# A change to a kernel

A Trainium2 kernel in raw Bass. Each change is traced through the code before it is run; then its result is given, and at the end why.

## The inputs

The reference program's inputs, by name, type and shape:

~~~text
x: float32 [2, 1024, 256]
cond_1024: float32 [2, 256]
L0_cond_gate_w: float32 [768, 4]
L0_cond_gate_b: float32 [4]
L0_cond_time_w: float32 [256, 8]
L0_cond_time_b: float32 [8]
L0_cond_ew1: float32 [4, 256, 1024]
L0_cond_eb1: float32 [4, 1024]
L0_cond_ew2: float32 [4, 1024, 256]
L0_cond_eb2: float32 [4, 256]
L0_cond_sw1: float32 [256, 1024]
L0_cond_sb1: float32 [1024]
L0_cond_sw2: float32 [1024, 256]
L0_cond_sb2: float32 [256]
L1_cond_W_z: float32 [256, 256]
L1_cond_U_z: float32 [256, 256]
L1_cond_C_z: float32 [256, 256]
L1_cond_b_z: float32 [256]
L1_cond_W_r: float32 [256, 256]
L1_cond_U_r: float32 [256, 256]
L1_cond_C_r: float32 [256, 256]
L1_cond_b_r: float32 [256]
L1_cond_W: float32 [256, 256]
L1_cond_U: float32 [256, 256]
L1_cond_C: float32 [256, 256]
L1_cond_b: float32 [256]
~~~

## The kernel

This version passes the check below. Parts that the changes do not touch are left out, as marked.

~~~python
from contextlib import ExitStack
import numpy as np
import concourse.bass as bass
from concourse import mybir
ALU = mybir.AluOpType
ACT = mybir.ActivationFunctionType
AX = mybir.AxisListType
F32 = mybir.dt.float32
F16 = mybir.dt.float16
BF16 = mybir.dt.bfloat16
I32 = mybir.dt.int32
P = 128
GATES = 3
R, Z, C = range(GATES)
STEPS = 16
GAIN = 2.0 ** 12
FP16_MAX = 65504.0
ROUND = 2 * STEPS
LEAD = 9
FILL = 40
def moe_gru_kernel(nc, x, cond, gate_w, gate_b, time_w, time_b, ew1, eb1, ew2, eb2, sw1, sb1, sw2, sb2,
                   w_z, u_z, c_z, b_z, w_r, u_r, c_r, b_r, w_h, u_h, c_h, b_h, branch_mask, out):
    B, T, D = x.shape
    E, _, H = ew1.shape
    BR = E + 1
    KC = D // P
    TC = P
    CH = T // TC
    COLS = TC * B
    HALF = COLS // 2
    BODIES = TC // STEPS
    HT = H // P
    SC = STEPS * B
    ST = KC * B
    THIRD = T // 3
# ... lines 36 to 40 left out
    UP, DOWN = "up", "down"
# ... lines 42 to 46 left out
    FFN_UNITS = {}
    for t in range(STEPS):
        for window in range(2):
# ... lines 50 to 52 left out
    GELU_STEPS = {t + window: e for (t, window), some in FFN_UNITS.items()
# ... lines 54 to 56 left out
    TAIL_PRODUCTS = {w: (p,) for w, p in zip(windows, products)}
    pieces = [(g, m, b) for g in range(GATES) for m in range(KC) for b in range(B)]
    TAIL_PIECES = {t: [] for t in (6, 7, 8, 9, 10, 11, 12, 13)}
# ... lines 60 to 62 left out
    ROWS = ROW_COND + B * KC
    ctx = ExitStack()
    with ctx:
        def sb(name, shape, dt=F32):
            return ctx.enter_context(nc.sbuf_tensor(name, shape, dt))
        def pb(name):
            return ctx.enter_context(nc.psum_tensor(name, [P, 512], F32))
        def sem(name):
            return ctx.enter_context(nc.semaphore(name))
# ... lines 72 to 94 left out
        h_hist = sb("h_hist", [P, ROUND, 2 * ST])
# ... lines 96 to 99 left out
        ident16 = sb("ident16", [P, P], BF16)
# ... lines 101 to 119 left out
        before = sb("before", [B, E, E])
        rank = sb("rank", [B, E])
        picked = sb("picked", [B, BR])
        spread = sb("spread", [B, BR, B])
        p_parts = sb("p_parts", [P, 2, KC, FILL], F16)
        h_parts = sb("h_parts", [P, 2, FILL // B, 2 * ST], F16)
        HI, LO = range(2)
        tanh_out = sb("tanh_out", [P, 2, ST])
        cand = sb("cand", [P, 2 * ST])
        blend = sb("blend", [P, 2 * ST])
        st = sb("st", [P, 2, ST])
        body_mark = sb("body_mark", [P, 1])
        PP, HH = range(2)
        gate_ps = [pb("r_ps"), pb("z_ps"), pb("c_ps")]
        up_ps = [pb("up0_ps"), pb("up1_ps")]
        y_ps = pb("y_ps")
        xp_ps = [pb("xp0_ps"), pb("xp1_ps")]
        rows_ps = xp_ps[1]
        h_now = h_hist[:, :, :].rearrange("p s (e two) -> p s e two", two=2)[:, :, :, 1]
        c_now = cand[:, :].rearrange("p (e two) -> p e two", two=2)[:, :, 1]
        blend_v = blend[:, :].rearrange("p (e two) -> p e two", two=2)
        gain = lambda g: 2.0 * GAIN if g == C else GAIN
        gate_v = [g[:, 0:KC * SC].rearrange("p (m s b) -> p m s b", m=KC, b=B) for g in gate_ps]
# ... lines 143 to 188 left out
        preact = sem("preact")
        act_done = sem("act_done")
        part_ready = sem("part_ready")
        state = sem("state")
# ... lines 193 to 195 left out
        turned = sem("turned")
        turned_copied = sem("turned_copied")
        out_written = sem("out_written")
        PARTS_STEP, STATE_STEP = 4, 5
        block = ctx.enter_context(nc.Block())
        def scale_tile(engine, c, e, half=None):
            at, width = (0, COLS) if half is None else (half * HALF, HALF)
            cols = hidden[:, e % 2, at:at + width]
            if e in (1, 2):
                w = gate_scale[:, e - 1, bass.ds(c * COLS + at, width)]
            else:
                cols = cols.rearrange("p (t b) -> p t b", b=B)
                w = expert_w[:, e, :].unsqueeze(1).broadcast_to([P, width // B, B])
            engine.tensor_tensor(cols, cols, w, ALU.mult).then_inc(scaled, 2 if half is None else 1)
        @block.sync
        def _(sp):
            for i in range(CH // 2):
                for b in range(B):
                    sp.dma_start(x_rows[:, 2 * i:2 * i + 2, b, :],
                                 x[b, 2 * i * P:(2 * i + 2) * P, :].rearrange("(c p) d -> p c d", p=P)
                                 ).then_inc(x_in[i], 16)
            sp.sem_inc(up_done, BR)
            sp.sem_inc(down_done, BR)
            sp.sem_inc(out_written, 2 * 16)
            def load_tile(c, j):
                units = c * (BODIES * BR) + j * BR
                for e in range(BR):
                    w1 = ew1[e, :, :] if e < E else sw1
                    w2 = ew2[e, :, :] if e < E else sw2
                    sp.wait_ge(up_done, units + (e + 1))
                    sp.dma_start(up_w[:, e, :, :],
                                 w1.rearrange("(k p) n -> p k n", p=P)[:, :, bass.ds(j * P, P)]
                                 ).then_inc(up_in[e], 16)
                    sp.wait_ge(down_done, units + (e + 1))
                    sp.dma_start(down_w[:, e, :], w2[bass.ds(j * P, P), :]).then_inc(down_in[e], 16)
            def store_body(n):
                sp.wait_ge(turned_copied, n + 2)
                for b in range(B):
                    sp.dma_start(out[b, bass.ds(n * STEPS, STEPS), :], out_rows[b:SC:B, :]
                                 ).then_inc(out_written, 16)
            lag = LEAD + 2
            for g in range(GATES):
                sp.dma_start(cf[:, g, :, :], c_in[g].rearrange("(k p) n -> p k n", p=P)).then_inc(cond_mats_in, 16)
            load_tile(0, 0)
            for g in range(GATES):
                for to, source in ((uf, u_in[g]), (wx, w_in[g])):
                    sp.dma_start(to[:, g, :, :], source.rearrange("(k p) n -> p k n", p=P)).then_inc(mats_in, 16)
            with sp.Fori(1, BODIES) as j:
                load_tile(0, j)
            assert lag // BODIES == 1
            with sp.Fori(0, lag % BODIES) as j:
                load_tile(lag // BODIES, j)
            with sp.Fori(lag % BODIES, BODIES) as j:
                load_tile(lag // BODIES, j)
                store_body(j + (lag // BODIES * BODIES - lag))
            with sp.Fori(lag // BODIES + 1, CH) as c:
                with sp.Fori(0, BODIES) as j:
                    load_tile(c, j)
                    store_body(c * BODIES + j - lag)
            with sp.Fori(CH * BODIES - lag, CH * BODIES) as n:
                store_body(n)
            sp.wait_ge(out_written, (CH * BODIES + 1) * 2 * 16)
# ... lines 258 to 272 left out
            def wait_apart(semaphore, value):
                pool.wait_ge(semaphore, value)
                pool.sem_inc(pool_passed, 1)
# ... lines 276 to 291 left out
            def add_body(c, j, first):
                n = c * BODIES + j
                wait_apart(body_h, n + 1)
                for k in range(KC):
                    pool.tensor_scalar(h_true[:, k, :].rearrange("p (s b) -> p s b", b=B),
                                       h_now[:, first:first + STEPS, k * B:(k + 1) * B],
                                       h_unscale[:, :], None, ALU.mult).then_inc(h_unscaled, 1)
                wait_apart(h_unscaled, KC * (n + 3))
                wait_apart(turned, n + 1)
                pool.tensor_tensor(out_feat[:, :, :], h_true[:, :, :],
                                   feat[:, :, bass.ds(c * COLS + j * SC, SC)], ALU.add
                                   ).then_inc(body_added, 1)
            def scale_tiles(c, j):
                for e in range(E):
                    wait_apart(gelu_done, (c * BODIES + j) * (2 * BR) + (2 * e + 3))
                    scale_tile(pool, c, e)
# ... lines 308 to 325 left out
            def body(c, j, first, ffn):
                split(c, j + 1)
                if ffn:
                    scale_tiles(c + 1, j + 1)
                add_body(c, j, first)
            def bodies(c, ffn):
                with pool.Fori(0, BODIES - 2, 2) as j:
                    body(c, j, 0, ffn)
                    body(c, j + 1, STEPS, ffn)
                body(c, BODIES - 2, 0, ffn)
# ... lines 336 to 346 left out
        def _(act):
# ... lines 348 to 375 left out
            def bias1(c, j):
                act.wait_ge(gelu_done, (c * BODIES + j) * (2 * BR) + 1)
                act.sem_inc(act_passed, 1)
                src = small_cols[:, 0:BR * HT].rearrange("p (e t) -> p e t", e=BR)
                act.activation(bias1_now[:, :].unsqueeze(2), src[:, :, bass.ds(j, 1)], ACT.Identity
                               ).then_inc(bias1_ready, 1)
            def gelu_ready(c, j, e):
                units = (c * BODIES + j) * BR
                if e == 0:
                    act.wait_ge(bias1_ready, c * BODIES + j + 1)
                act.wait_ge(up_done, units + (BR + e + 1))
                if e != 1:
                    act.wait_ge(down_done, units + (BR if e == 0 else BR + e - 1))
            def gelu(e, half=None):
                cols = slice(0, COLS) if half is None else slice(half * HALF, (half + 1) * HALF)
                act.activation(hidden[:, e % 2, cols], up_ps[e % 2][:, cols], ACT.Gelu_apprx_tanh,
                               bias=bias1_now[:, e:e + 1]).then_inc(gelu_done, 2 if half is None else 1)
            def gate_tanh(t, g, first):
                act.wait_ge(preact, (first + t) * GATES + g + 1)
                act.activation((c_now if g == C else tanh_out[:, g, :]).rearrange("p (m b) -> p m b", b=B),
                               gate_v[g][:, :, t, :], ACT.Tanh,
                               scale=0.5 / GAIN).then_inc(act_done, 1)
            def input_part(c, g, m, b):
                if m == 0 and b == 0:
                    act.wait_ge(xp_done, c * GATES + (g + 1))
                    if g == 0:
                        act.wait_ge(split_ready, c * BODIES + 1)
                act.activation(
                    xpart[:, g * KC + m, :].rearrange("p (t b) -> p t b", b=B)[:, :, b],
                    xp_ps[g % 2][:, m * COLS:(m + 1) * COLS].rearrange("p (t b) -> p t b", b=B)[:, :, b],
                    ACT.Identity, bias=gate_bias[:, g, m, b:b + 1], scale=gain(g)).then_inc(xp_ready, 1)
            def copy_rows(n):
                act.wait_ge(out_written, n * (2 * 16))
                act.wait_ge(turned, n + 1)
                act.activation(out_rows[:, :], rows_ps[0:SC, 0:D], ACT.Copy).then_inc(turned_copied, 1)
            def gru_body(c, j, first, ffn=None, tail=None):
                for t in range(STEPS):
                    for g in range(GATES):
                        gate_tanh(t, g, first)
                    if ffn and t == 0:
                        bias1(*ffn)
                    if ffn and t in GELU_STEPS:
                        gelu_ready(*ffn, GELU_STEPS[t])
                        gelu(GELU_STEPS[t])
                    if t == 5:
                        copy_rows(c * BODIES + j)
                    if tail is not None:
                        for piece in TAIL_PIECES.get(t, ()):
                            input_part(tail, *piece)
                if first > 0:
                    act.drain()
                    act.sem_inc(preact, -ROUND * GATES)
            def feed_forward(c, j):
                bias1(c, j)
                for e in range(BR):
                    gelu_ready(c, j, e)
                    for half in range(2):
                        gelu(e, half)
            feed_forward(0, 0)
            with act.Fori(1, BODIES) as j:
                feed_forward(0, j)
            act.wait_ge(gbias_made, 1)
            for pieces in TAIL_PIECES.values():
                for piece in pieces:
                    input_part(0, *piece)
            feed_forward(1, 0)
            with act.Fori(0, CH - 2) as c:
                with act.Fori(0, BODIES - 2, 2) as j:
                    gru_body(c, j, 0, ffn=(c + 1, j + 1))
                    gru_body(c, j + 1, STEPS, ffn=(c + 1, j + 2))
                gru_body(c, BODIES - 2, 0, ffn=(c + 1, BODIES - 1))
                gru_body(c, BODIES - 1, STEPS, ffn=(c + 2, 0), tail=c + 1)
            with act.Fori(0, BODIES - 2, 2) as j:
                gru_body(CH - 2, j, 0, ffn=(CH - 1, j + 1))
                gru_body(CH - 2, j + 1, STEPS, ffn=(CH - 1, j + 2))
            gru_body(CH - 2, BODIES - 2, 0, ffn=(CH - 1, BODIES - 1))
            gru_body(CH - 2, BODIES - 1, STEPS, tail=CH - 1)
            with act.Fori(0, BODIES, 2) as j:
                gru_body(CH - 1, j, 0)
                gru_body(CH - 1, j + 1, STEPS)
            copy_rows(CH * BODIES)
        @block.vector
        def _(dve):
            chain = [0]
            def link(ins):
                chain[0] += 1
                ins.then_inc(setup_chain, 1)
                dve.wait_ge(setup_chain, chain[0])
            dve.memset(before[:, :, :], 0.0)
            dve.memset(p_parts[:, :, :, :], 0.0)
            dve.memset(h_parts[:, :, :, :], 0.0).then_inc(part_ready, PARTS_STEP)
            dve.memset(h_hist[:, :, :], 0.0)
            dve.sem_inc(h_unscaled, 2 * KC)
            dve.memset(cand[:, :], 0.0)
            dve.memset(blend[:, :], 0.0)
            link(dve.memset(picked[:, :], 1.0))
            dve.memset(st[:, :, :], 0.0).then_inc(state, STATE_STEP)
            for e in range(1, E):
                dve.memset(before[:, e, 0:e], 1.0)
            link(dve.memset(gate_scale[:, :, :], 0.0))
            def make_rows(lo, hi):
                return dve.tensor_tensor(
                    branch_rows[:, lo * B:hi * B].rearrange("e (t b) -> e t b", b=B),
                    mask_rows[:, lo:hi].unsqueeze(2).broadcast_to([BR, hi - lo, B]),
                    branch_w[:, :].unsqueeze(1).broadcast_to([BR, hi - lo, B]), ALU.mult)
# ... lines 481 to 565 left out
            def residual(c, quarter):
                if quarter == 0:
                    dve.wait_ge(down_done, (c + 1) * (BODIES * BR) + BR)
                k, half = divmod(quarter, 2)
                here = feat[:, k, bass.ds(c * COLS + half * HALF, HALF)]
                at = k * COLS + half * HALF
                dve.tensor_tensor(here, y_ps[:, at:at + HALF], here, ALU.add).then_inc(feat_ready, 1)
            def gru_body(c, j, first, ffn=None, tail=None):
                n = c * BODIES + j
                for t in range(STEPS):
                    gate0 = (first + t) * GATES
                    s0 = (first + t + 1) * STATE_STEP
                    sq = lambda ap: ap.rearrange("p (m b) -> p m b", b=B)
                    tr, tz = sq(tanh_out[:, R, :]), tanh_out[:, Z, :]
                    prev = sq(h_now[:, (first + t - 1) % ROUND, :])
                    p = lambda i: p_parts[:, i, :, 0:B]
                    dve.wait_ge(act_done, gate0 + 1)
                    dve.wait_ge(state, s0 - 1)
                    dve.scalar_tensor_tensor(p(HI), tr, 1.0, prev, ALU.add, ALU.mult).then_inc(part_ready, 1)
                    dve.scalar_tensor_tensor(sq(st[:, PP, :]), tr, 1.0, prev, ALU.add, ALU.mult).then_inc(state, 1)
                    dve.wait_ge(state, s0 + 1)
                    dve.tensor_tensor(p(LO), sq(st[:, PP, :]), p(HI), ALU.subtract).then_inc(part_ready, 1)
                    dve.wait_ge(act_done, gate0 + 2)
                    dve.tensor_scalar(blend_v[:, :, 0], tz, 1.0, half_s[:, :], ALU.add, ALU.mult).then_inc(state, 1)
                    dve.scalar_tensor_tensor(blend_v[:, :, 1], tz, 1.0, st[:, HH, :], ALU.subtract, ALU.mult
                                             ).then_inc(state, 1)
                    dve.wait_ge(act_done, gate0 + 3)
                    dve.wait_ge(state, s0 + 3)
                    if t == 0:
                        dve.wait_ge(h_unscaled, KC * (n + 1))
                    dve.tensor_tensor_scan(h_parts[:, HI, 0, :], cand[:, :], blend[:, :], 0.0, ALU.mult, ALU.add
                                           ).then_inc(part_ready, 1)
                    dve.tensor_tensor_scan(h_hist[:, first + t, :], cand[:, :], blend[:, :], 0.0, ALU.mult, ALU.add
                                           ).then_inc(state, 1)
                    dve.wait_ge(state, s0 + 4)
                    dve.tensor_tensor(h_parts[:, LO, 0, :], h_hist[:, first + t, :], h_parts[:, HI, 0, :],
                                      ALU.subtract).then_inc(part_ready, 1)
                    dve.tensor_scalar(st[:, HH, :], h_now[:, first + t, :], -0.5, None, ALU.mult).then_inc(state, 1)
                    if t == STEPS - 1:
                        dve.memset(body_mark[:, :], 0.0).then_inc(body_h, 1)
                    if tail is not None:
                        for quarter in ((0,), (1,), (2, 3))[t] if t < 3 else ():
                            residual(tail, quarter)
                if first > 0:
                    dve.drain()
                    dve.sem_inc(act_done, -ROUND * GATES)
                    dve.sem_inc(state, -ROUND * STATE_STEP)
            def feed_forward(c, j):
                for e in range(E):
                    for half in range(2):
                        dve.wait_ge(gelu_done, (c * BODIES + j) * (2 * BR) + (2 * e + half + 2))
                        scale_tile(dve, c, e, half)
            with dve.Fori(0, BODIES) as j:
                feed_forward(0, j)
            for quarter in range(4):
                residual(0, quarter)
            make_rows(TC, T).then_inc(rows_made, 1)
            feed_forward(1, 0)
            with dve.Fori(0, CH - 2) as c:
                with dve.Fori(0, BODIES - 2, 2) as j:
                    gru_body(c, j, 0, ffn=(c + 1, j + 1))
                    gru_body(c, j + 1, STEPS, ffn=(c + 1, j + 2))
                gru_body(c, BODIES - 2, 0, ffn=(c + 1, BODIES - 1))
                gru_body(c, BODIES - 1, STEPS, ffn=(c + 2, 0), tail=c + 1)
            with dve.Fori(0, BODIES - 2, 2) as j:
                gru_body(CH - 2, j, 0, ffn=(CH - 1, j + 1))
                gru_body(CH - 2, j + 1, STEPS, ffn=(CH - 1, j + 2))
            gru_body(CH - 2, BODIES - 2, 0, ffn=(CH - 1, BODIES - 1))
            gru_body(CH - 2, BODIES - 1, STEPS, tail=CH - 1)
            with dve.Fori(0, BODIES, 2) as j:
                gru_body(CH - 1, j, 0)
                gru_body(CH - 1, j + 1, STEPS)
        @block.tensor
        def _(pe):
            mm = pe.matmul
# ... lines 641 to 689 left out
            def output_bias(c):
                for m in range(KC):
                    mm(y_ps[:, m * COLS:(m + 1) * COLS], bias2_rows[:, m * P:(m + 1) * P],
                       branch_rows[:, bass.ds(c * COLS, COLS)],
                       start=(m == 0), stop=False, skip_group_check=True)
            def chunk_columns(c):
                flat = feat[:, :, :].rearrange("p k n -> p (k n)")
                cols = {}
                for k in range(KC):
                    for half in range(2):
                        at = k * (T * B) + half * HALF + c * COLS
                        at = at if isinstance(at, int) else pe.snap(at)
                        cols[k, half] = flat[:, bass.ds(at, HALF)]
                        if half == 0:
                            cols[k, None] = flat[:, bass.ds(at, COLS)]
                return cols
            def up_ready(c, j, e):
                n = c * BODIES + j
                pe.wait_ge(up_in[e], (n + 1) * 16)
                if e != 1:
                    pe.wait_ge(gelu_done, n * (2 * BR) + (1 if e == 0 else 2 * e - 1))
            def up(cols, e, k, half=None):
                at, width = (0, COLS) if half is None else (half * HALF, HALF)
                last = mm(up_ps[e % 2][:, at:at + width], up_w[:, e, k, :],
                          cols[k, half],
                          start=(k == 0 and at == 0), stop=(k == KC - 1), skip_group_check=True)
                if k == KC - 1 and half != 0:
                    last.then_inc(up_done, 1)
            def down_ready(c, j, e):
                n = c * BODIES + j
                pe.wait_ge(down_in[e], (n + 1) * 16)
                if e < E:
                    pe.wait_ge(scaled, n * (2 * E) + (2 * e + 2))
                else:
                    pe.wait_ge(gelu_done, (n + 1) * (2 * BR) + 1)
            def down(e, m, half=None):
                at, width = (0, COLS) if half is None else (half * HALF, HALF)
                last = mm(y_ps[:, m * COLS + at:m * COLS + at + width], down_w[:, e, m * P:(m + 1) * P],
                          hidden[:, e % 2, at:at + width],
                          start=False, stop=(m == KC - 1), skip_group_check=True)
                if m == KC - 1 and half != 0:
                    last.then_inc(down_done, 1)
            def gate_input(c, cols, g, m, k):
                if m == 0 and k == 0:
                    if g == 0:
                        pe.wait_ge(feat_ready, (c + 1) * 4)
                    else:
                        pe.wait_ge(xp_ready, c * (GATES * KC * B) + (g - 1) * (KC * B) + 1)
                last = mm(xp_ps[g % 2][:, m * COLS:(m + 1) * COLS], wx[:, g, k, m * P:(m + 1) * P],
                          cols[k, None], start=(m == 0 and k == 0),
                          stop=(k == KC - 1), skip_group_check=True)
                if m == KC - 1 and k == KC - 1:
                    last.then_inc(xp_done, 1)
            def turn_body(n):
                pe.wait_ge(body_added, n + 1)
                for k in range(KC):
                    last = pe.transpose(rows_ps[0:SC, k * P:(k + 1) * P], out_feat[:, k, :], ident[:, :])
                last.then_inc(turned, 1)
            def inject(g, last_of_body):
                for i in range(3):
                    last = mm(gate_ps[g][:, 0:KC * SC], ident16[:, :],
                              xsplit[:, i, g * KC:(g + 1) * KC, :].rearrange("p k n -> p (k n)"),
                              start=(i == 0), stop=(i == 2), skip_group_check=True)
                if last_of_body:
                    last.then_inc(injected, 1)
            def recur(g, t, part, i, weights, stop=False):
                for m in range(KC):
                    for k in range(KC):
                        moving = (p_parts[:, i, k, :] if part is p_parts else
                                  h_parts[:, i, :, (2 * k) * B + 1:(2 * k + 2) * B:2])
                        for at, w in enumerate(weights):
                            last = mm(gate_ps[g][:, m * SC + t * B:m * SC + t * B + FILL],
                                      w[:, g, k, m * P:(m + 1) * P], moving, start=False,
                                      stop=stop and k == KC - 1 and at == len(weights) - 1,
                                      skip_group_check=True)
                return last
            BOTH, HIGH = (u_high, u_mid), (u_high,)
            def gap_work(c, j, t, window, cols, ffn, tail, tail_cols):
                if t == 1 and window == 1:
                    turn_body(c * BODIES + j)
                if tail is not None and t == 3 and window == 0 and ffn:
                    pe.wait_ge(feat_ready, (tail + 1) * 4)
                    output_bias(tail + 1)
                if ffn:
                    if t == 0 and window == 0:
                        up_ready(*ffn, 0)
                    for kind, e, unit in FFN_UNITS[t, window]:
                        if kind == UP:
                            up(cols, e, unit % 2, unit // 2)
                        else:
                            down(e, unit % 2, unit // 2)
                    for kind, e, unit in FFN_UNITS.get((t + window, 1 - window), ()):
                        if unit == 0:
                            (up_ready if kind == UP else down_ready)(*ffn, e)
                if tail is not None:
                    for product in TAIL_PRODUCTS.get((t, window), ()):
                        gate_input(tail, tail_cols, *product)
            def gru_body(c, j, first, cols, ffn=None, tail=None, tail_cols=None, last=False):
                n = c * BODIES + j
                for t in range(STEPS):
                    before_n = (first + t) * PARTS_STEP
                    pe.wait_ge(part_ready, before_n + 3)
                    recur(R, t, h_parts, HI, BOTH)
                    pe.wait_ge(part_ready, before_n + 4)
                    recur(R, t, h_parts, LO, HIGH, stop=True).then_inc(preact, 1)
                    if t == 0:
                        inject(Z, False)
                        inject(C, True)
                    recur(Z, t, h_parts, HI, BOTH)
                    recur(Z, t, h_parts, LO, HIGH, stop=True).then_inc(preact, 1)
                    gap_work(c, j, t, 0, cols, ffn, tail, tail_cols)
                    pe.wait_ge(part_ready, before_n + 5)
                    recur(C, t, p_parts, HI, BOTH)
                    pe.wait_ge(part_ready, before_n + 6)
                    recur(C, t, p_parts, LO, HIGH, stop=True).then_inc(preact, 1)
                    gap_work(c, j, t, 1, cols, ffn, tail, tail_cols)
                    if t == STEPS - 1 and not last:
                        pe.wait_ge(split_ready, n + 3)
                        inject(R, False)
                if first > 0 and not last:
                    pe.drain()
                    pe.sem_inc(part_ready, -ROUND * PARTS_STEP)
            def feed_forward(c, j, cols):
                for e in range(BR + 1):
                    if e < BR:
                        up_ready(c, j, e)
                        for k in range(KC):
                            up(cols, e, k)
                    if e > 0:
                        down_ready(c, j, e - 1)
                        for m in range(KC):
                            down(e - 1, m)
            pe.wait_ge(scales_made, 1)
            output_bias(0)
            with pe.Fori(0, BODIES) as j:
                feed_forward(0, j, chunk_columns(0))
            pe.wait_ge(feat_ready, 4)
            pe.wait_ge(mats_in, 16 * 2 * GATES)
# ... lines 828 to 834 left out
            pe.wait_ge(gbias_made, 1)
            pe.wait_ge(split_ready, 2)
            inject(R, False)
            with pe.Fori(0, CH - 2) as c:
                cols = chunk_columns(c + 1)
                with pe.Fori(0, BODIES - 2, 2) as j:
                    gru_body(c, j, 0, cols, ffn=(c + 1, j + 1))
                    gru_body(c, j + 1, STEPS, cols, ffn=(c + 1, j + 2))
                gru_body(c, BODIES - 2, 0, cols, ffn=(c + 1, BODIES - 1))
                gru_body(c, BODIES - 1, STEPS, chunk_columns(c + 2), ffn=(c + 2, 0), tail=c + 1, tail_cols=cols)
            cols = chunk_columns(CH - 1)
            with pe.Fori(0, BODIES - 2, 2) as j:
                gru_body(CH - 2, j, 0, cols, ffn=(CH - 1, j + 1))
                gru_body(CH - 2, j + 1, STEPS, cols, ffn=(CH - 1, j + 2))
            gru_body(CH - 2, BODIES - 2, 0, cols, ffn=(CH - 1, BODIES - 1))
            gru_body(CH - 2, BODIES - 1, STEPS, None, tail=CH - 1, tail_cols=cols)
            with pe.Fori(0, BODIES - 2, 2) as j:
                gru_body(CH - 1, j, 0, None)
                gru_body(CH - 1, j + 1, STEPS, None)
            gru_body(CH - 1, BODIES - 2, 0, None)
            gru_body(CH - 1, BODIES - 1, STEPS, None, last=True)
            turn_body(CH * BODIES)
_INS = ['x', 'cond_1024', 'L0_cond_gate_w', 'L0_cond_gate_b', 'L0_cond_time_w', 'L0_cond_time_b',
        'L0_cond_ew1', 'L0_cond_eb1', 'L0_cond_ew2', 'L0_cond_eb2', 'L0_cond_sw1', 'L0_cond_sb1',
# ... lines 859 to 861 left out
def kernel(**inputs):
# ... lines 863 to 872 left out
    args = [nc.dram_tensor(name, a.shape, mybir.dt.from_np(a.dtype), kind="ExternalInput").ap()
            for name, a in arrays.items()]
    out = nc.dram_tensor("out", (b, t, d), F32, kind="ExternalOutput").ap()
# ... lines 876 to 879 left out
~~~

## The check

Each version is built for the chip and then run in the instruction-level simulator with its race detector on. The run must end, and the outputs must be finite and agree with the reference within bounds. A version can fail by a data race, a semaphore race, a deadlock, NaN or inf, wrong values, a read of memory that it has not written, or a refusal by the build. The simulator fills memory that was never written with NaN and refuses most reads of bytes that still belong to an earlier tile.

## Change 1, to the kernel above

~~~diff
--- before.py
+++ after.py
@@ -18,6 +18,8 @@
 ROUND = 2 * STEPS
 LEAD = 9
 FILL = 40
+H_FILL = 20
+IDLE_FILL = (256, 512)
 def moe_gru_kernel(nc, x, cond, gate_w, gate_b, time_w, time_b, ew1, eb1, ew2, eb2, sw1, sb1, sw2, sb2,
                    w_z, u_z, c_z, b_z, w_r, u_r, c_r, b_r, w_h, u_h, c_h, b_h, branch_mask, out):
     B, T, D = x.shape
@@ -122,21 +124,25 @@
         picked = sb("picked", [B, BR])
         spread = sb("spread", [B, BR, B])
         p_parts = sb("p_parts", [P, 2, KC, FILL], F16)
+        keep_warm = sb("keep_warm", [P, max(IDLE_FILL)], BF16)
         h_parts = sb("h_parts", [P, 2, FILL // B, 2 * ST], F16)
         HI, LO = range(2)
-        tanh_out = sb("tanh_out", [P, 2, ST])
-        cand = sb("cand", [P, 2 * ST])
         blend = sb("blend", [P, 2 * ST])
-        st = sb("st", [P, 2, ST])
+        half_h = sb("half_h", [P, ST])
         body_mark = sb("body_mark", [P, 1])
-        PP, HH = range(2)
         gate_ps = [pb("r_ps"), pb("z_ps"), pb("c_ps")]
         up_ps = [pb("up0_ps"), pb("up1_ps")]
         y_ps = pb("y_ps")
         xp_ps = [pb("xp0_ps"), pb("xp1_ps")]
         rows_ps = xp_ps[1]
+        AT = 256
+        tanh_r, tanh_z = gate_ps[R][:, AT:AT + ST], gate_ps[Z][:, AT:AT + ST]
+        cand = gate_ps[C][:, AT:AT + 2 * ST]
+        product = gate_ps[R][:, AT + ST:AT + 2 * ST]
+        h_fresh = gate_ps[C][:, AT + 2 * ST:AT + 4 * ST]
         h_now = h_hist[:, :, :].rearrange("p s (e two) -> p s e two", two=2)[:, :, :, 1]
-        c_now = cand[:, :].rearrange("p (e two) -> p e two", two=2)[:, :, 1]
+        h_fresh_v = h_fresh.rearrange("p (e two) -> p e two", two=2)[:, :, 1]
+        c_now = cand.rearrange("p (e two) -> p e two", two=2)[:, :, 1]
         blend_v = blend[:, :].rearrange("p (e two) -> p e two", two=2)
         gain = lambda g: 2.0 * GAIN if g == C else GAIN
         gate_v = [g[:, 0:KC * SC].rearrange("p (m s b) -> p m s b", m=KC, b=B) for g in gate_ps]
@@ -196,8 +202,14 @@
         turned = sem("turned")
         turned_copied = sem("turned_copied")
         out_written = sem("out_written")
-        PARTS_STEP, STATE_STEP = 4, 5
+        PARTS_STEP, STATE_STEP = 4, 6
         block = ctx.enter_context(nc.Block())
+        def ffn_tile(n):
+            tile = n + BODIES + 1
+            return divmod(tile, BODIES) if tile < CH * BODIES else None
+        def tail_chunk(n):
+            c, j = divmod(n, BODIES)
+            return c + 1 if j == BODIES - 1 and c < CH - 1 else None
         def scale_tile(engine, c, e, half=None):
             at, width = (0, COLS) if half is None else (half * HALF, HALF)
             cols = hidden[:, e % 2, at:at + width]
@@ -392,7 +404,7 @@
                                bias=bias1_now[:, e:e + 1]).then_inc(gelu_done, 2 if half is None else 1)
             def gate_tanh(t, g, first):
                 act.wait_ge(preact, (first + t) * GATES + g + 1)
-                act.activation((c_now if g == C else tanh_out[:, g, :]).rearrange("p (m b) -> p m b", b=B),
+                act.activation((c_now, tanh_r, tanh_z)[(g + 1) % GATES].rearrange("p (m b) -> p m b", b=B),
                                gate_v[g][:, :, t, :], ACT.Tanh,
                                scale=0.5 / GAIN).then_inc(act_done, 1)
             def input_part(c, g, m, b):
@@ -408,23 +420,20 @@
                 act.wait_ge(out_written, n * (2 * 16))
                 act.wait_ge(turned, n + 1)
                 act.activation(out_rows[:, :], rows_ps[0:SC, 0:D], ACT.Copy).then_inc(turned_copied, 1)
-            def gru_body(c, j, first, ffn=None, tail=None):
+            def gru_body(n, ffn, tail):
                 for t in range(STEPS):
                     for g in range(GATES):
-                        gate_tanh(t, g, first)
+                        gate_tanh(t, g, n * STEPS)
                     if ffn and t == 0:
                         bias1(*ffn)
                     if ffn and t in GELU_STEPS:
                         gelu_ready(*ffn, GELU_STEPS[t])
                         gelu(GELU_STEPS[t])
                     if t == 5:
-                        copy_rows(c * BODIES + j)
+                        copy_rows(n)
                     if tail is not None:
                         for piece in TAIL_PIECES.get(t, ()):
                             input_part(tail, *piece)
-                if first > 0:
-                    act.drain()
-                    act.sem_inc(preact, -ROUND * GATES)
             def feed_forward(c, j):
                 bias1(c, j)
                 for e in range(BR):
@@ -432,27 +441,15 @@
                     for half in range(2):
                         gelu(e, half)
             feed_forward(0, 0)
-            with act.Fori(1, BODIES) as j:
+            for j in range(1, BODIES):
                 feed_forward(0, j)
             act.wait_ge(gbias_made, 1)
             for pieces in TAIL_PIECES.values():
                 for piece in pieces:
                     input_part(0, *piece)
             feed_forward(1, 0)
-            with act.Fori(0, CH - 2) as c:
-                with act.Fori(0, BODIES - 2, 2) as j:
-                    gru_body(c, j, 0, ffn=(c + 1, j + 1))
-                    gru_body(c, j + 1, STEPS, ffn=(c + 1, j + 2))
-                gru_body(c, BODIES - 2, 0, ffn=(c + 1, BODIES - 1))
-                gru_body(c, BODIES - 1, STEPS, ffn=(c + 2, 0), tail=c + 1)
-            with act.Fori(0, BODIES - 2, 2) as j:
-                gru_body(CH - 2, j, 0, ffn=(CH - 1, j + 1))
-                gru_body(CH - 2, j + 1, STEPS, ffn=(CH - 1, j + 2))
-            gru_body(CH - 2, BODIES - 2, 0, ffn=(CH - 1, BODIES - 1))
-            gru_body(CH - 2, BODIES - 1, STEPS, tail=CH - 1)
-            with act.Fori(0, BODIES, 2) as j:
-                gru_body(CH - 1, j, 0)
-                gru_body(CH - 1, j + 1, STEPS)
+            for n in range(CH * BODIES):
+                gru_body(n, ffn_tile(n), tail_chunk(n))
             copy_rows(CH * BODIES)
         @block.vector
         def _(dve):
@@ -462,14 +459,15 @@
                 ins.then_inc(setup_chain, 1)
                 dve.wait_ge(setup_chain, chain[0])
             dve.memset(before[:, :, :], 0.0)
+            dve.memset(keep_warm[:, :], 1.0)
             dve.memset(p_parts[:, :, :, :], 0.0)
             dve.memset(h_parts[:, :, :, :], 0.0).then_inc(part_ready, PARTS_STEP)
             dve.memset(h_hist[:, :, :], 0.0)
             dve.sem_inc(h_unscaled, 2 * KC)
-            dve.memset(cand[:, :], 0.0)
+            dve.memset(cand, 0.0)
             dve.memset(blend[:, :], 0.0)
             link(dve.memset(picked[:, :], 1.0))
-            dve.memset(st[:, :, :], 0.0).then_inc(state, STATE_STEP)
+            dve.memset(half_h[:, :], 0.0).then_inc(state, STATE_STEP)
             for e in range(1, E):
                 dve.memset(before[:, e, 0:e], 1.0)
             link(dve.memset(gate_scale[:, :, :], 0.0))
@@ -570,71 +568,57 @@
                 here = feat[:, k, bass.ds(c * COLS + half * HALF, HALF)]
                 at = k * COLS + half * HALF
                 dve.tensor_tensor(here, y_ps[:, at:at + HALF], here, ALU.add).then_inc(feat_ready, 1)
-            def gru_body(c, j, first, ffn=None, tail=None):
-                n = c * BODIES + j
+            def gru_body(n, tail):
+                first = n * STEPS
                 for t in range(STEPS):
                     gate0 = (first + t) * GATES
                     s0 = (first + t + 1) * STATE_STEP
                     sq = lambda ap: ap.rearrange("p (m b) -> p m b", b=B)
-                    tr, tz = sq(tanh_out[:, R, :]), tanh_out[:, Z, :]
+                    tr, tz = sq(tanh_r), tanh_z
                     prev = sq(h_now[:, (first + t - 1) % ROUND, :])
                     p = lambda i: p_parts[:, i, :, 0:B]
                     dve.wait_ge(act_done, gate0 + 1)
                     dve.wait_ge(state, s0 - 1)
                     dve.scalar_tensor_tensor(p(HI), tr, 1.0, prev, ALU.add, ALU.mult).then_inc(part_ready, 1)
-                    dve.scalar_tensor_tensor(sq(st[:, PP, :]), tr, 1.0, prev, ALU.add, ALU.mult).then_inc(state, 1)
+                    dve.scalar_tensor_tensor(sq(product), tr, 1.0, prev, ALU.add, ALU.mult).then_inc(state, 1)
                     dve.wait_ge(state, s0 + 1)
-                    dve.tensor_tensor(p(LO), sq(st[:, PP, :]), p(HI), ALU.subtract).then_inc(part_ready, 1)
+                    dve.tensor_tensor(p(LO), sq(product), p(HI), ALU.subtract).then_inc(part_ready, 1)
                     dve.wait_ge(act_done, gate0 + 2)
                     dve.tensor_scalar(blend_v[:, :, 0], tz, 1.0, half_s[:, :], ALU.add, ALU.mult).then_inc(state, 1)
-                    dve.scalar_tensor_tensor(blend_v[:, :, 1], tz, 1.0, st[:, HH, :], ALU.subtract, ALU.mult
+                    dve.scalar_tensor_tensor(blend_v[:, :, 1], tz, 1.0, half_h[:, :], ALU.subtract, ALU.mult
                                              ).then_inc(state, 1)
                     dve.wait_ge(act_done, gate0 + 3)
                     dve.wait_ge(state, s0 + 3)
                     if t == 0:
                         dve.wait_ge(h_unscaled, KC * (n + 1))
-                    dve.tensor_tensor_scan(h_parts[:, HI, 0, :], cand[:, :], blend[:, :], 0.0, ALU.mult, ALU.add
+                    dve.tensor_tensor_scan(h_parts[:, HI, 0, :], cand, blend[:, :], 0.0, ALU.mult, ALU.add
                                            ).then_inc(part_ready, 1)
-                    dve.tensor_tensor_scan(h_hist[:, first + t, :], cand[:, :], blend[:, :], 0.0, ALU.mult, ALU.add
+                    dve.tensor_tensor_scan(h_fresh, cand, blend[:, :], 0.0, ALU.mult, ALU.add
+                                           ).then_inc(state, 1)
+                    dve.tensor_tensor_scan(h_hist[:, (first + t) % ROUND, :], cand, blend[:, :], 0.0, ALU.mult, ALU.add
                                            ).then_inc(state, 1)
                     dve.wait_ge(state, s0 + 4)
-                    dve.tensor_tensor(h_parts[:, LO, 0, :], h_hist[:, first + t, :], h_parts[:, HI, 0, :],
+                    dve.tensor_tensor(h_parts[:, LO, 0, :], h_fresh, h_parts[:, HI, 0, :],
                                       ALU.subtract).then_inc(part_ready, 1)
-                    dve.tensor_scalar(st[:, HH, :], h_now[:, first + t, :], -0.5, None, ALU.mult).then_inc(state, 1)
+                    dve.tensor_scalar(half_h[:, :], h_fresh_v, -0.5, None, ALU.mult).then_inc(state, 1)
                     if t == STEPS - 1:
                         dve.memset(body_mark[:, :], 0.0).then_inc(body_h, 1)
                     if tail is not None:
                         for quarter in ((0,), (1,), (2, 3))[t] if t < 3 else ():
                             residual(tail, quarter)
-                if first > 0:
-                    dve.drain()
-                    dve.sem_inc(act_done, -ROUND * GATES)
-                    dve.sem_inc(state, -ROUND * STATE_STEP)
             def feed_forward(c, j):
                 for e in range(E):
                     for half in range(2):
                         dve.wait_ge(gelu_done, (c * BODIES + j) * (2 * BR) + (2 * e + half + 2))
                         scale_tile(dve, c, e, half)
-            with dve.Fori(0, BODIES) as j:
+            for j in range(BODIES):
                 feed_forward(0, j)
             for quarter in range(4):
                 residual(0, quarter)
             make_rows(TC, T).then_inc(rows_made, 1)
             feed_forward(1, 0)
-            with dve.Fori(0, CH - 2) as c:
-                with dve.Fori(0, BODIES - 2, 2) as j:
-                    gru_body(c, j, 0, ffn=(c + 1, j + 1))
-                    gru_body(c, j + 1, STEPS, ffn=(c + 1, j + 2))
-                gru_body(c, BODIES - 2, 0, ffn=(c + 1, BODIES - 1))
-                gru_body(c, BODIES - 1, STEPS, ffn=(c + 2, 0), tail=c + 1)
-            with dve.Fori(0, BODIES - 2, 2) as j:
-                gru_body(CH - 2, j, 0, ffn=(CH - 1, j + 1))
-                gru_body(CH - 2, j + 1, STEPS, ffn=(CH - 1, j + 2))
-            gru_body(CH - 2, BODIES - 2, 0, ffn=(CH - 1, BODIES - 1))
-            gru_body(CH - 2, BODIES - 1, STEPS, tail=CH - 1)
-            with dve.Fori(0, BODIES, 2) as j:
-                gru_body(CH - 1, j, 0)
-                gru_body(CH - 1, j + 1, STEPS)
+            for n in range(CH * BODIES):
+                gru_body(n, tail_chunk(n))
         @block.tensor
         def _(pe):
             mm = pe.matmul
@@ -698,7 +682,6 @@
                 for k in range(KC):
                     for half in range(2):
                         at = k * (T * B) + half * HALF + c * COLS
-                        at = at if isinstance(at, int) else pe.snap(at)
                         cols[k, half] = flat[:, bass.ds(at, HALF)]
                         if half == 0:
                             cols[k, None] = flat[:, bass.ds(at, COLS)]
@@ -752,21 +735,22 @@
                               start=(i == 0), stop=(i == 2), skip_group_check=True)
                 if last_of_body:
                     last.then_inc(injected, 1)
-            def recur(g, t, part, i, weights, stop=False):
-                for m in range(KC):
-                    for k in range(KC):
-                        moving = (p_parts[:, i, k, :] if part is p_parts else
-                                  h_parts[:, i, :, (2 * k) * B + 1:(2 * k + 2) * B:2])
-                        for at, w in enumerate(weights):
-                            last = mm(gate_ps[g][:, m * SC + t * B:m * SC + t * B + FILL],
-                                      w[:, g, k, m * P:(m + 1) * P], moving, start=False,
-                                      stop=stop and k == KC - 1 and at == len(weights) - 1,
-                                      skip_group_check=True)
+            TILES = [(m, k) for m in range(KC) for k in range(KC)]
+            def recur(g, t, part, i, weights, tile, stop=False):
+                m, k = tile
+                width = FILL if part is p_parts else H_FILL
+                moving = (p_parts[:, i, k, :] if part is p_parts else
+                          h_parts[:, i, 0:H_FILL // B, (2 * k) * B + 1:(2 * k + 2) * B:2])
+                for at, w in enumerate(weights):
+                    last = mm(gate_ps[g][:, m * SC + t * B:m * SC + t * B + width],
+                              w[:, g, k, m * P:(m + 1) * P], moving, start=False,
+                              stop=stop and k == KC - 1 and at == len(weights) - 1,
+                              skip_group_check=True)
                 return last
             BOTH, HIGH = (u_high, u_mid), (u_high,)
-            def gap_work(c, j, t, window, cols, ffn, tail, tail_cols):
+            def gap_work(n, t, window, cols, ffn, tail, tail_cols):
                 if t == 1 and window == 1:
-                    turn_body(c * BODIES + j)
+                    turn_body(n)
                 if tail is not None and t == 3 and window == 0 and ffn:
                     pe.wait_ge(feat_ready, (tail + 1) * 4)
                     output_bias(tail + 1)
@@ -784,31 +768,47 @@
                 if tail is not None:
                     for product in TAIL_PRODUCTS.get((t, window), ()):
                         gate_input(tail, tail_cols, *product)
-            def gru_body(c, j, first, cols, ffn=None, tail=None, tail_cols=None, last=False):
-                n = c * BODIES + j
+                if not ffn and tail is None:
+                    for _ in range(1 + window):
+                        mm(up_ps[0][:, 0:IDLE_FILL[window]], ident16[:, :], keep_warm[:, 0:IDLE_FILL[window]],
+                           start=True, stop=True, skip_group_check=True)
+            def gru_body(n, ffn, tail, last):
+                cols = chunk_columns(ffn[0]) if ffn else None
+                tail_cols = chunk_columns(tail) if tail is not None else None
                 for t in range(STEPS):
-                    before_n = (first + t) * PARTS_STEP
+                    before_n = (n * STEPS + t) * PARTS_STEP
                     pe.wait_ge(part_ready, before_n + 3)
-                    recur(R, t, h_parts, HI, BOTH)
-                    pe.wait_ge(part_ready, before_n + 4)
-                    recur(R, t, h_parts, LO, HIGH, stop=True).then_inc(preact, 1)
+                    for tile in TILES:
+                        recur(R, t, h_parts, HI, BOTH, tile)
                     if t == 0:
                         inject(Z, False)
+                    early = 1 if t == 0 else 3
+                    for tile in TILES[:early]:
+                        recur(Z, t, h_parts, HI, BOTH, tile)
+                    pe.wait_ge(part_ready, before_n + 4)
+                    for tile in TILES:
+                        last_mm = recur(R, t, h_parts, LO, HIGH, tile, stop=True)
+                    last_mm.then_inc(preact, 1)
+                    for tile in TILES[early:]:
+                        recur(Z, t, h_parts, HI, BOTH, tile)
+                    for tile in TILES:
+                        last_mm = recur(Z, t, h_parts, LO, HIGH, tile, stop=True)
+                    last_mm.then_inc(preact, 1)
+                    if t == 0:
+                        pe.wait_ge(state, (n * STEPS + 1) * STATE_STEP)
                         inject(C, True)
-                    recur(Z, t, h_parts, HI, BOTH)
-                    recur(Z, t, h_parts, LO, HIGH, stop=True).then_inc(preact, 1)
-                    gap_work(c, j, t, 0, cols, ffn, tail, tail_cols)
+                    gap_work(n, t, 0, cols, ffn, tail, tail_cols)
                     pe.wait_ge(part_ready, before_n + 5)
-                    recur(C, t, p_parts, HI, BOTH)
+                    for tile in TILES:
+                        recur(C, t, p_parts, HI, BOTH, tile)
                     pe.wait_ge(part_ready, before_n + 6)
-                    recur(C, t, p_parts, LO, HIGH, stop=True).then_inc(preact, 1)
-                    gap_work(c, j, t, 1, cols, ffn, tail, tail_cols)
+                    for tile in TILES:
+                        last_mm = recur(C, t, p_parts, LO, HIGH, tile, stop=True)
+                    last_mm.then_inc(preact, 1)
+                    gap_work(n, t, 1, cols, ffn, tail, tail_cols)
                     if t == STEPS - 1 and not last:
                         pe.wait_ge(split_ready, n + 3)
                         inject(R, False)
-                if first > 0 and not last:
-                    pe.drain()
-                    pe.sem_inc(part_ready, -ROUND * PARTS_STEP)
             def feed_forward(c, j, cols):
                 for e in range(BR + 1):
                     if e < BR:
@@ -821,7 +821,7 @@
                             down(e - 1, m)
             pe.wait_ge(scales_made, 1)
             output_bias(0)
-            with pe.Fori(0, BODIES) as j:
+            for j in range(BODIES):
                 feed_forward(0, j, chunk_columns(0))
             pe.wait_ge(feat_ready, 4)
             pe.wait_ge(mats_in, 16 * 2 * GATES)
@@ -835,24 +835,8 @@
             pe.wait_ge(gbias_made, 1)
             pe.wait_ge(split_ready, 2)
             inject(R, False)
-            with pe.Fori(0, CH - 2) as c:
-                cols = chunk_columns(c + 1)
-                with pe.Fori(0, BODIES - 2, 2) as j:
-                    gru_body(c, j, 0, cols, ffn=(c + 1, j + 1))
-                    gru_body(c, j + 1, STEPS, cols, ffn=(c + 1, j + 2))
-                gru_body(c, BODIES - 2, 0, cols, ffn=(c + 1, BODIES - 1))
-                gru_body(c, BODIES - 1, STEPS, chunk_columns(c + 2), ffn=(c + 2, 0), tail=c + 1, tail_cols=cols)
-            cols = chunk_columns(CH - 1)
-            with pe.Fori(0, BODIES - 2, 2) as j:
-                gru_body(CH - 2, j, 0, cols, ffn=(CH - 1, j + 1))
-                gru_body(CH - 2, j + 1, STEPS, cols, ffn=(CH - 1, j + 2))
-            gru_body(CH - 2, BODIES - 2, 0, cols, ffn=(CH - 1, BODIES - 1))
-            gru_body(CH - 2, BODIES - 1, STEPS, None, tail=CH - 1, tail_cols=cols)
-            with pe.Fori(0, BODIES - 2, 2) as j:
-                gru_body(CH - 1, j, 0, None)
-                gru_body(CH - 1, j + 1, STEPS, None)
-            gru_body(CH - 1, BODIES - 2, 0, None)
-            gru_body(CH - 1, BODIES - 1, STEPS, None, last=True)
+            for n in range(CH * BODIES):
+                gru_body(n, ffn_tile(n), tail_chunk(n), n == CH * BODIES - 1)
             turn_body(CH * BODIES)
 _INS = ['x', 'cond_1024', 'L0_cond_gate_w', 'L0_cond_gate_b', 'L0_cond_time_w', 'L0_cond_time_b',
         'L0_cond_ew1', 'L0_cond_eb1', 'L0_cond_ew2', 'L0_cond_eb2', 'L0_cond_sw1', 'L0_cond_sb1',
~~~

### Trace

1. The hunks in order.
 - Constants `H_FILL = 20` and `IDLE_FILL = (256, 512)` are added.
 - SBUF: `keep_warm` (bf16, 512 columns) and `half_h` arrive; `tanh_out`, `cand` and `st` go.
 - PSUM: `tanh_r`, `tanh_z`, `cand`, `product` and `h_fresh` are placed in the three gate banks from column 256.
 - `STATE_STEP` goes from 5 to 6; `ffn_tile` and `tail_chunk` are added.
 - ACT: the tanh destinations change; loops are unrolled; the `preact` subtraction and drain go.
 - DVE: memsets change; operands move; there is one extra scan; subtractions and drain go.
 - PE: `snap` is removed; `recur` works per tile; Z work starts earlier; `inject(C)` comes later behind a `state` wait; idle matmuls are added; the `part_ready` subtraction goes.

2. Shapes. `y_ps` holds `KC * COLS` columns in 512. With KC=2 and B=2: COLS=256, SC=32, ST=4. Gate columns are 0:64, and the furthest fill write is 32+30+40=102. The new areas are R 256:260 (`tanh_r`) and 260:264 (`product`), Z 256:260, C 256:264 (`cand`) and 264:272 (`h_fresh`). No bytes overlap in the printed lines. `inject` with `start=True` clears bits, not data, as the Trainium skill's PSUM page says, so the zeros in even columns of `cand` survive it.

3. Operand legality. Does any DVE instruction take two PSUM tensors? p(HI): `tr` and SBUF `prev`. p(LO): `product` and SBUF p(HI). blend: `tz` and `half_h`. Scans: `cand` and SBUF `blend`. h LO: `h_fresh` and SBUF `h_parts`. `half_h`: one input. One PSUM tensor each; all PSUM writes are fp32. The idle matmul has bf16 on both sides and at most 512 columns.

4. State counting. Per step: product 1, blends 2 and 3, `h_fresh` 4, `h_hist` 5, `half_h` 6. The initial value is 6. Step 0: s0=6, wait 5, then 7 after product, 9 after both blends, 10 after `h_fresh`. Step 1: s0=12, wait 11, which is the `h_hist` scan of step 0, so `prev` is written. Step 17: s0=108, wait 107, again the fifth increment of step 16. Waiting 13 in step 1 also covers `half_h` before blend reads it. No stage is off by one.

5. Bank R. PE writes R for t+1 after `part_ready` before_n+3, incremented by the h HI scan of t. That scan follows p(HI), product and p(LO), the only DVE users of R; p(HI) waited for tanh R. For step 0 the value is 4 against 3 and 4; for step 1 the threshold is 7: 4 initial, p(HI) 5, p(LO) 6, h HI 7. `inject(R)` at t=15 comes after before_n+6, which is p(LO), the last reader of `product`. Ordered.

6. Bank Z. The early `recur(Z...)` tiles and `inject(Z)` come after before_n+3. The h HI scan waited `state` s0+3, both blends, which are the readers of `tanh_z`, and blend waited for tanh Z. So Z is free when PE writes it, even before the R low part. At t=0 `inject(Z)` still precedes every Z accumulation.

7. Bank C is the tightest. At t=0 PE waits `(n*STEPS+1)*STATE_STEP`: 6 for n=0, 102 for n=1, which is the `half_h` of the preceding step, the last reader of `h_fresh`. At other t, `recur(C)` waits before_n+5, from p(HI) of the same step. Can `half_h` of t-1 still be reading C then? DVE waited only s0-1, the fifth increment. But p(HI) stands behind `half_h`, and the Trainium skill's PSUM page calls the VectorE queue strict FIFO, with increments firing at completion. p(LO) waits s0+1, which does include `half_h`, but PE starts at p(HI). The order therefore rests on FIFO completion of `half_h` before p(HI); the VectorE page's stale-read warning concerns a following read of written data, which is not the case here. This is a residual risk rather than a demonstrated conflict.

8. ACT against DVE in one bank. While DVE works on R, ACT does tanh Z in bank Z; while DVE blends from Z, ACT does tanh C in C; DVE enters C only after `act_done` gate0+3. ACT returns to R only after `preact` for t+1, which needs h LO. ACT rewrites `cand` only after PE consumed p LO of t+1, which followed `state` s0+1, past all scans. The index `(g + 1) % GATES` gives tanh_r, tanh_z, c_now for g=0,1,2.

9. `h_hist` and Pool. DVE now waits for `h_fresh` (s0+4), not for the `h_hist` scan, before `body_mark`. Does `body_h` still prove that scan? The memset is two instructions behind it on the same FIFO, so its completion increment comes later. Slots: body 0 uses 0:16, body 1 16:32, body 2 0:16, matching Pool's `first`; step 0 reads slot 31, zeroed. The WAR wait `KC*(n+1)` is kept.

10. Removed subtractions and drains. All waits now use absolute counts: `(first+t)*GATES` with first=n*16, and no engine subtracts. In body 2, `preact` must reach 97 for t=0; 96 come from two bodies. The printed Pool and SP code uses none of the four counters. The Trainium skill does not say what a semaphore's largest value is.

11. Schedule functions. n=0 gives tile 9, (1,1); n=7 gives (2,0) and tail 1; n=8*CH-9 gives None and tail CH-1; later both None. These match the old calls, and so do `cols` and `tail_cols`. `bass.ds` with integer starts was already used for chunk 0.

12. Accumulation. `h_parts` slots 0:10 with two columns give 20, equal to `width`; slots 1 to 9 are zero, so later columns gain zeros. Every (m,k) tile is issued once for HI and once for LO in both orders: early 1 plus 3, or 3 plus 1. `preact` fires on the last tile.

13. Idle matmuls write `up_ps[0]` from body (CH-1)*8 on. The last FFN tile ran two bodies earlier and its final `down_ready` waits for every gelu, so ACT no longer reads the bank. `keep_warm` is memset ahead of the `part_ready` increment of `h_parts`.

14. Setup. `dve.memset(cand, 0.0)` now writes bank C at the start. Would setup matmuls use columns 256 and up of C later, or collide with the memset? Setup on PE and DVE (lines 641 to 689, 481 to 565, 828 to 834) is left out, so this stays undecided. The printed matmuls into C begin after `part_ready` 3 and `state` 6, both past the memset.

15. Weighing. The counters, banks and operands all close on printed lines. The riskiest new access is `half_h` reading `h_fresh_v` in bank C against `recur(C)`; it is closed at t=0 by the added `state` wait and otherwise by p(HI)'s increment behind it in FIFO. The hidden use of the gate banks in setup is the remaining doubt. A pass is forecast; a bank conflict would be the next likeliest.

Verdict before the run: it passes the check (chance of passing: 75 in 100).

### Result

The version passed the check. It also gave the right result on a Trainium2 chip.

## Why change 1 passed

A near version failed with a data race:

~~~text
PsumBankConflict: PSUM bank conflict (core 0): PE WRITE(c_ps) and the earlier DVE READ(c_ps) both use PSUM bank 2, partitions 0-31, and nothing orders them: the earlier instruction is DVE instruction #301 and engine PE is only synchronized with DVE instructions through #300.
Prior Instruction I-9417 : DVE TensorScalarPtr out=[dt.float32@half_h_set:[[4, 128], [1, 4]]] in=[dt.float32@c_ps_set+265:[[512, 128], [2, 4]], -0.5] op0=AluOpType.mult reverse0=False op1=AluOpType.bypass reverse1=False apply_transpose=False is_tensor_scalar_addr=False is_scalar_tensor_tensor=False is_tensor_tensor_scan=False negate_second_output=False  update:S[state]++1
[cut]
~~~

From that version to this one:

~~~diff
--- before.py
+++ after.py
@@ -796,4 +796,5 @@
                     last_mm.then_inc(preact, 1)
                     if t == 0:
+                        pe.wait_ge(state, (n * STEPS + 1) * STATE_STEP)
                         inject(C, True)
                     gap_work(n, t, 0, cols, ffn, tail, tail_cols)
~~~

The tightest place is bank C at the first step of a body. `half_h` is now made from `h_fresh_v`, a PSUM read in `c_ps`. It follows the DVE instruction that makes the low part of `h_parts`. PE's wait `before_n + 4` is met by that low-part increment, so it leaves the next instruction unordered.

The near version called `inject(C, True)` with only this wait. Its message fits: the DVE READ is the TensorScalarPtr with factor -0.5 at `c_ps_set+265` (256+8+1, `h_fresh_v`), #301, while PE is synchronized only through #300, the low-part subtract directly in front of it. `inject(C, True)` is the PE writer: the one added line stands directly before it, and with that line the fault is gone.

The added `pe.wait_ge(state, (n * STEPS + 1) * STATE_STEP)` waits for the sixth increment of the previous step, made by `half_h`: 6 before body 0 (the setup memset), 102 before body 1.

At other steps PE first writes C after `before_n + 5`, from p(HI), which stands behind `half_h` on DVE. The message's "through #300" treats a later DVE increment as covering earlier instructions, and the PSUM page gives the strict FIFO. The deciding rule, one bank and quadrant never used by two engines at once, comes from that page and the message. The old kernel read this operand from SBUF, as `h_now` of `h_hist`. The near version on a chip: not run.

The trace in hindsight. Step 7 decided it: it named `half_h` as the last reader of `h_fresh` that PE's wait at t=0 must cover, gave 6 and 102, and covered the other steps through p(HI); the pass settles that residual doubt in the simulator.

Step 9 is false: "The memset is two instructions behind it". The low-part subtract and `half_h` stand between, so it is the third behind; the conclusion holds.

Step 14 is false: "both past the memset". `part_ready` reaches 4 at the `h_parts` memset, ahead of `dve.memset(cand, 0.0)`; only `state` 6 comes after it. `pe.wait_ge(feat_ready, 4)` also orders it.

Step 14's question about setup rested on left-out lines; the pass settles it for this version. Step 10's doubt about the largest semaphore value is settled by the simulator run and the chip run of this version for the counts used here.

To carry over. When a DVE operand moves from SBUF into a PSUM bank that TensorE also writes, find the last DVE access to that bank and check that TensorE's wait needs that instruction's increment or a later one, not the increment just before it.
